# Level-weight selection in the first phase: GpSimd mask products and VectorE reductions replaced by VectorE predicated copies into pre-filled tables

A Trainium2 kernel in raw Bass, reviewed for correctness before it was run.

## The reference

~~~python
import numpy as np
import jax
import jax.numpy as jnp
def _softmax(x, axis=-1):
    return jax.nn.softmax(x, axis=axis)
def _gelu(x):
    return jax.nn.gelu(x, approximate=True)
def _silu(x):
    return jax.nn.silu(x)
def _sigmoid(x):
    return jax.nn.sigmoid(x)
def _layernorm(x, axis=-1, eps=1e-05):
    m = jnp.mean(x, axis=axis, keepdims=True)
    v = jnp.var(x, axis=axis, keepdims=True)
    return (x - m) / jnp.sqrt(v + eps)
def _scatter_add(tgt, idx, src, axis=0):
    return tgt.at[idx].add(src)
def _segment_sum(src, seg, n):
    return jax.ops.segment_sum(src, seg, n)
kernel_name = 'mk_seq_postln_d1_jaxref_r4_55e439'
def setup_inputs(seed: int=0):
    np.random.seed(seed)
    _w = jnp.asarray
    def _L0_attn_setup():
        import jax, jax.numpy as jnp
        import numpy as np
        B, T, D = (1, 512, 256)
        H, S, LV = (16, 64, 12)
        HD = D // H
        NEG = -1e+30
        def _level_matrix(length, num_levels):
            t = np.arange(length)
            xor = t[:, None] ^ t[None, :]
            lv = np.zeros((length, length), dtype=np.int32)
            for k in range(num_levels - 1):
                lv += (xor >= 1 << k).astype(np.int32)
            return jnp.asarray(lv)
        def _forward(x, Wq, Wk, Wv, Wdl, Wdt, Wout, A_log, dt_bias, Lp, ln_g, ln_b):
            Bb, Tt, Dd = x.shape
            Q = (x @ Wq.T).reshape(Bb, Tt, H, S)
            K = (x @ Wk.T).reshape(Bb, Tt, H, S)
            V = (x @ Wv.T).reshape(Bb, Tt, H, HD)
            dl = (x @ Wdl.T).reshape(Bb, Tt, H, LV)
            A = -jnp.exp(A_log)
            dt = jax.nn.softplus(x @ Wdt.T + dt_bias)
            g = A[None, None, :] * dt
            Lam = jax.nn.softplus(Lp[None, None] * dl)
            cg = jnp.cumsum(g, axis=1)
            diff = cg[:, :, None, :] - cg[:, None, :, :]
            tri = np.tril(np.ones((Tt, Tt), dtype=bool))
            decay = jnp.exp(jnp.where(tri[None, :, :, None], diff, NEG))
            levels = _level_matrix(Tt, LV)
            lam_ts = jnp.take_along_axis(Lam[:, :, :, None, :], levels[None, :, None, :, None], axis=-1)[..., 0]
            scores = jnp.einsum('bthd,bshd->bhts', Q, K) * S ** (-0.5)
            Wmat = scores * jnp.transpose(decay, (0, 3, 1, 2)) * jnp.transpose(lam_ts, (0, 2, 1, 3))
            Y = jnp.einsum('bhts,bshd->bthd', Wmat, V).reshape(Bb, Tt, H * HD)
            o = Y @ Wout.T + x
            mu = o.mean(-1, keepdims=True)
            var = ((o - mu) ** 2).mean(-1, keepdims=True)
            return (o - mu) * jax.lax.rsqrt(var + 1e-05) * ln_g + ln_b
        ks = jax.random.split(jax.random.key(seed), 8)
        n = jax.random.normal
        w = 0.02
        return {'x': n(ks[0], (B, T, D), jnp.float32), 'Wq': n(ks[1], (H * S, D), jnp.float32) * w, 'Wk': n(ks[2], (H * S, D), jnp.float32) * w, 'Wv': n(ks[3], (H * HD, D), jnp.float32) * w, 'Wdl': n(ks[4], (H * LV, D), jnp.float32) * w, 'Wdt': n(ks[5], (H, D), jnp.float32) * w, 'Wout': n(ks[6], (D, H * HD), jnp.float32) * w, 'A_log': jnp.log(jnp.arange(1, H + 1, dtype=jnp.float32)), 'dt_bias': n(ks[7], (H,), jnp.float32), 'Lp': jnp.ones((H, LV), jnp.float32), 'ln_g': jnp.ones((D,), jnp.float32), 'ln_b': jnp.zeros((D,), jnp.float32)}
    _L0_attn_in = _L0_attn_setup()
    def _L0_ffn_setup():
        import jax, jax.numpy as jnp
        import numpy as np
        from jax import lax
        T, B, I, M, O = (64, 64, 256, 256, 256)
        def _xavier(key, shape):
            fan_out, fan_in = shape
            limit = float(np.sqrt(6.0 / (fan_in + fan_out)))
            return jax.random.uniform(key, shape, jnp.float32, -limit, limit)
        key = jax.random.key(seed)
        ks = jax.random.split(key, 9)
        x = jax.random.normal(ks[0], (T, B, I), jnp.float32)
        return {'x': x, 'wf': _xavier(ks[1], (M, I)), 'uf': _xavier(ks[2], (M, M)), 'bf': jnp.zeros((M,), jnp.float32), 'wi': _xavier(ks[3], (M, I)), 'ui': _xavier(ks[4], (M, M)), 'bi': jnp.zeros((M,), jnp.float32), 'wc': _xavier(ks[5], (M, I)), 'uc': _xavier(ks[6], (M, M)), 'bc': jnp.zeros((M,), jnp.float32), 'wo': _xavier(ks[7], (O, I)), 'uo': _xavier(ks[8], (O, M)), 'bo': jnp.zeros((O,), jnp.float32), 'in_c': jnp.zeros((M,), jnp.float32)}
    _L0_ffn_in = _L0_ffn_setup()
    _d = {'L0_attn_x': _L0_attn_in['x'], 'L0_attn_Wq': _L0_attn_in['Wq'], 'L0_attn_Wk': _L0_attn_in['Wk'], 'L0_attn_Wv': _L0_attn_in['Wv'], 'L0_attn_Wdl': _L0_attn_in['Wdl'], 'L0_attn_Wdt': _L0_attn_in['Wdt'], 'L0_attn_Wout': _L0_attn_in['Wout'], 'L0_attn_A_log': _L0_attn_in['A_log'], 'L0_attn_dt_bias': _L0_attn_in['dt_bias'], 'L0_attn_Lp': _L0_attn_in['Lp'], 'L0_attn_ln_g': _L0_attn_in['ln_g'], 'L0_attn_ln_b': _L0_attn_in['ln_b'], 'L0_ffn_wf': _L0_ffn_in['wf'], 'L0_ffn_uf': _L0_ffn_in['uf'], 'L0_ffn_bf': _L0_ffn_in['bf'], 'L0_ffn_wi': _L0_ffn_in['wi'], 'L0_ffn_ui': _L0_ffn_in['ui'], 'L0_ffn_bi': _L0_ffn_in['bi'], 'L0_ffn_wc': _L0_ffn_in['wc'], 'L0_ffn_uc': _L0_ffn_in['uc'], 'L0_ffn_bc': _L0_ffn_in['bc'], 'L0_ffn_wo': _L0_ffn_in['wo'], 'L0_ffn_uo': _L0_ffn_in['uo'], 'L0_ffn_bo': _L0_ffn_in['bo'], 'L0_ffn_in_c': _L0_ffn_in['in_c']}
    _x0 = _d['L0_attn_x']
    _d['L0_attn_x'] = jax.random.normal(jax.random.fold_in(jax.random.key(seed), 1), (2, 2048, 256), dtype=_x0.dtype)
    del _x0
    return _d
def reference(L0_attn_x, L0_attn_Wq, L0_attn_Wk, L0_attn_Wv, L0_attn_Wdl, L0_attn_Wdt, L0_attn_Wout, L0_attn_A_log, L0_attn_dt_bias, L0_attn_Lp, L0_attn_ln_g, L0_attn_ln_b, L0_ffn_wf, L0_ffn_uf, L0_ffn_bf, L0_ffn_wi, L0_ffn_ui, L0_ffn_bi, L0_ffn_wc, L0_ffn_uc, L0_ffn_bc, L0_ffn_wo, L0_ffn_uo, L0_ffn_bo, L0_ffn_in_c):
    def _L0_attn_ref(x, Wq, Wk, Wv, Wdl, Wdt, Wout, A_log, dt_bias, Lp, ln_g, ln_b):
        import jax, jax.numpy as jnp
        import numpy as np
        B, T, D = (1, 512, 256)
        H, S, LV = (16, 64, 12)
        HD = D // H
        NEG = -1e+30
        def _level_matrix(length, num_levels):
            t = np.arange(length)
            xor = t[:, None] ^ t[None, :]
            lv = np.zeros((length, length), dtype=np.int32)
            for k in range(num_levels - 1):
                lv += (xor >= 1 << k).astype(np.int32)
            return jnp.asarray(lv)
        def _forward(x, Wq, Wk, Wv, Wdl, Wdt, Wout, A_log, dt_bias, Lp, ln_g, ln_b):
            Bb, Tt, Dd = x.shape
            Q = (x @ Wq.T).reshape(Bb, Tt, H, S)
            K = (x @ Wk.T).reshape(Bb, Tt, H, S)
            V = (x @ Wv.T).reshape(Bb, Tt, H, HD)
            dl = (x @ Wdl.T).reshape(Bb, Tt, H, LV)
            A = -jnp.exp(A_log)
            dt = jax.nn.softplus(x @ Wdt.T + dt_bias)
            g = A[None, None, :] * dt
            Lam = jax.nn.softplus(Lp[None, None] * dl)
            cg = jnp.cumsum(g, axis=1)
            diff = cg[:, :, None, :] - cg[:, None, :, :]
            tri = np.tril(np.ones((Tt, Tt), dtype=bool))
            decay = jnp.exp(jnp.where(tri[None, :, :, None], diff, NEG))
            levels = _level_matrix(Tt, LV)
            lam_ts = jnp.take_along_axis(Lam[:, :, :, None, :], levels[None, :, None, :, None], axis=-1)[..., 0]
            scores = jnp.einsum('bthd,bshd->bhts', Q, K) * S ** (-0.5)
            Wmat = scores * jnp.transpose(decay, (0, 3, 1, 2)) * jnp.transpose(lam_ts, (0, 2, 1, 3))
            Y = jnp.einsum('bhts,bshd->bthd', Wmat, V).reshape(Bb, Tt, H * HD)
            o = Y @ Wout.T + x
            mu = o.mean(-1, keepdims=True)
            var = ((o - mu) ** 2).mean(-1, keepdims=True)
            return (o - mu) * jax.lax.rsqrt(var + 1e-05) * ln_g + ln_b
        return _forward(x, Wq, Wk, Wv, Wdl, Wdt, Wout, A_log, dt_bias, Lp, ln_g, ln_b)
    def _L0_ffn_ref(x, wf, uf, bf, wi, ui, bi, wc, uc, bc, wo, uo, bo, in_c):
        import jax, jax.numpy as jnp
        import numpy as np
        from jax import lax
        T, B, I, M, O = (64, 64, 256, 256, 256)
        def _xavier(key, shape):
            fan_out, fan_in = shape
            limit = float(np.sqrt(6.0 / (fan_in + fan_out)))
            return jax.random.uniform(key, shape, jnp.float32, -limit, limit)
        batch = x.shape[1]
        c0 = jnp.broadcast_to(in_c, (batch, in_c.shape[0]))
        def step(c, xt):
            ft = jax.nn.sigmoid(xt @ wf.T + c @ uf.T + bf)
            it = jax.nn.sigmoid(xt @ wi.T + c @ ui.T + bi)
            gt = jnp.tanh(xt @ wc.T + c @ uc.T + bc)
            c = ft * c + it * gt
            return (c, None)
        c_final, _ = lax.scan(step, c0, x)
        h = jnp.tanh(jnp.einsum('tbi,oi->tbo', x, wo) + c_final @ uo.T + bo)
        return h
    x = L0_attn_x
    x = _layernorm(x + _L0_attn_ref(x, L0_attn_Wq, L0_attn_Wk, L0_attn_Wv, L0_attn_Wdl, L0_attn_Wdt, L0_attn_Wout, L0_attn_A_log, L0_attn_dt_bias, L0_attn_Lp, L0_attn_ln_g, L0_attn_ln_b), axis=-1)
    x = _layernorm(x + _L0_ffn_ref(x, L0_ffn_wf, L0_ffn_uf, L0_ffn_bf, L0_ffn_wi, L0_ffn_ui, L0_ffn_bi, L0_ffn_wc, L0_ffn_uc, L0_ffn_bc, L0_ffn_wo, L0_ffn_uo, L0_ffn_bo, L0_ffn_in_c), axis=-1)
    return x
_drawn_inputs = setup_inputs
def setup_inputs(seed=0):
    import zlib
    import numpy as np
    out = dict(_drawn_inputs(seed))
    spreads = {'L0_attn_Lp': (1.0, 0.2),
     'L0_attn_ln_g': (1.0, 0.2),
     'L0_attn_ln_b': (0.0, 0.1),
     'L0_ffn_bf': (0.0, 0.1),
     'L0_ffn_bi': (0.0, 0.1),
     'L0_ffn_bc': (0.0, 0.1),
     'L0_ffn_bo': (0.0, 0.1),
     'L0_ffn_in_c': (0.0, 0.1)}
    factors = {}
    for name, (base, spread) in spreads.items():
        noise = np.random.default_rng([zlib.crc32(name.encode()), seed]).standard_normal(out[name].shape)
        drawn = base * np.exp(spread * noise) if base else spread * noise
        out[name] = jnp.asarray(drawn.astype(out[name].dtype))
    for name, factor in factors.items():
        out[name] = (out[name] * factor).astype(out[name].dtype)
    return out
~~~

## The kernel before

This version passed the check below.

Parts that the change does not touch are left out, as marked.

~~~python
import numpy as np
import concourse.bass as bass
from concourse import mybir
from contextlib import ExitStack
P = 128
F32 = mybir.dt.float32
F32R = mybir.dt.float32r
ALU = mybir.AluOpType
ACT = mybir.ActivationFunctionType
AX = mybir.AxisListType
H = 16
LV = 12
NL = LV + 1
NT = 4096
NC = NT // P
CB = 16
NSG = NC // 2
NG = 4 * NC
NEG = -1.0e30
LN2_64 = 64.0 * float(np.log(2.0))
TINY = 2.0 ** -64
EPS = 1e-5
C_TRI, C_ONE, C_ID = 0, 128, 256
C_MC, C_MF, C_NC, C_NF, C_OWN, C_EPS = 384, 408, 488, 496, 512, 520
C_HALF, C_END = 521, 522
B_LP, B_BI, B_AL, B_G, B_B, B_BO = 0, 208, 416, 432, 688, 944
B_END = 1200
WF, WI, WC, UF, UI, UC, WO, UO = range(8)
def heads_of(g):
    return [8 * (g // 2) + (g % 2) + 2 * i for i in range(4)]
def bc(ap, axis, n):
    shape = list(ap.shape)
    shape.insert(axis, n)
    return ap.unsqueeze(axis).broadcast_to(shape)
STEPS = range(-17, NG + 13)
FIRST_FFN = NG + 2
def token_jobs(s):
    out = []
    for d, j in ((11, 7), (0, 0), (0, 1), (1, 2), (3, 8), (4, 3), (5, 4), (6, 5)):
# ... lines 40 to 55 left out
def misc_jobs(s):
    out = []
    if 0 <= s < NG:
# ... lines 59 to 63 left out
        if s % 4 == 2 and cc < CB - 1:
            out += [("state", ci, 0)]
    for sg, j in token_jobs(s):
        if j == 3:
            out += [("cgt", sg, 0)]
    for sg, j in token_jobs(s):
        if j == 0:
            out += [("tok", sg, 0), ("tok", sg, 1)]
    return out
MISC = {}
# ... lines 74 to 76 left out
INTER = {ci: n for n, ci in enumerate([c for c in range(NC) if c % CB])}
STATE = {ci: n for n, ci in enumerate([c for c in range(NC) if c % CB < CB - 1])}
MERGE = {ci: n for n, ci in enumerate([c for c in STATE if c % 2])}
# ... lines 80 to 90 left out
UNITS = ffn_units()
GATE = {u[1:]: n for n, u in enumerate([u for u in UNITS if u[0] == "g"])}
TURN = {u[1:]: n for n, u in enumerate([u for u in UNITS if u[0] == "t"])}
YUSE = {u: n for n, u in enumerate([u for u in UNITS if u[0] == "t" or (u[0] == "o" and u[1] < 16)])}
# ... lines 95 to 101 left out
def program(nc, x, xT, wqk, wtok, wout, wffn, cst, bcv, fv, out):
    ctx = ExitStack()
    with ctx:
        def sb(name, shape, dt=F32):
            return ctx.enter_context(nc.sbuf_tensor(name, shape, dt))
        def sem(name):
            return ctx.enter_context(nc.semaphore(name))
        banks = [ctx.enter_context(nc.psum_tensor(f"bank{i}", [P, 512], F32)) for i in range(8)]
        PB, XB, YB, MB = banks[1:3], banks[3], banks[4:6], banks[6:8]
# ... lines 111 to 114 left out
        wo = sb("wo", [P, 2, 256])
        cs = sb("cs", [P, C_END])
        bv = sb("bv", [P, B_END])
        fvs = sb("fvs", [P, 8])
# ... lines 119 to 136 left out
        first = ExitStack()
        def sb1(name, shape, dt=F32):
            return first.enter_context(nc.sbuf_tensor(name, shape, dt))
        xH, xL = [[sb1(f"{n}{i}", [P, 2, 256], F32R) for i in range(2)] for n in ("xH", "xL")]
        QT = [sb1(f"QT{i}", [P, 8, 256]) for i in range(2)]
        KT = [sb1(f"KT{i}", [P, 8, 256]) for i in range(2)]
        Kt = sb1("Kt", [P, 1024])
        V = [sb1(f"V{i}", [P, 2, 256]) for i in range(3)]
        Vw = [sb1(f"Vw{i}", [P, 2, 256]) for i in range(2)]
        pre = sb1("pre", [P, 2, 208])
        t1, t2, t3, t4, t5 = [sb1(f"t{i}", [P, 2, 208]) for i in range(1, 6)]
        ll = sb1("ll", [P, 2, 208])
        eA = sb1("eA", [P, H])
        gg = sb1("gg", [P, 2, H])
        cgt = sb1("cgt", [P, 2, 2 * H])
        ncg = [sb1(f"ncg{i}", [P, 2, H]) for i in range(2)]
        dcol = sb1("dcol", [P, 2, H])
        dv = sb1("dv", [P, 2, H])
        dec = [sb1(f"dec{i}", [P, 2, 8]) for i in range(2)]
        coef = [sb1(f"coef{i}", [P, 2, H, 4]) for i in range(2)]
        lfp = sb1("lfp", [P, 1280])
        lcp = sb1("lcp", [P, 384])
        Lf = [sb1(f"Lf{i}", [P, H, 16]) for i in range(4)]
        Lc = [sb1(f"Lc{i}", [P, H, 8]) for i in range(4)]
        X = [sb1(f"X{i}", [P, 512]) for i in range(3)]
        E = [sb1(f"E{i}", [P, 512]) for i in range(2)]
        W = [sb1(f"W{i}", [P, 512]) for i in range(2)]
        S = sb1("S", [P, 8, 4, 16])
        Sd = sb1("Sd", [P, 8, 2, 64])
        zt = sb1("zt", [P, 1024])
        zr = [sb1(f"zr{i}", [P, 256]) for i in range(2)]
        first.close()
        yH, yL = [[[sb(f"{n}{t}{i}", [P, 2, 512], F32R) for i in range(2)] for t in range(2)] for n in ("yH", "yL")]
        gb = [[sb(f"g{i}{n}", [P, 512]) for n in range(3)] for i in range(2)]
        c1 = [sb(f"c1{i}", [P, 2, 512]) for i in range(2)]
        c1H, c1L, c2H, c2L = [[sb(f"{n}{i}", [P, 2, 512], F32R) for i in range(2)] for n in ("c1H", "c1L", "c2H", "c2L")]
        cu = [sb(f"cu{i}", [P, 256]) for i in range(2)]
        hh = [sb(f"hh{i}", [P, 512]) for i in range(2)]
        st3 = sb("st3", [P, 4, 6])
        ident = cs[:, C_ID:C_ID + 128]
        c0 = fvs[:, 6:8]
        ring = [banks[0:3], [banks[3], banks[6], banks[7]]]
# ... lines 179 to 183 left out
        ov = out.rearrange("(t n p) d -> p t n d", t=2, p=P)
        l_wt, l_cst, l_wo, l_out = sem("l_wt"), sem("l_cst"), sem("l_wo"), sem("l_out")
        l_wq = [sem(f"l_wq{i}") for i in range(4)]
        l_xt = [sem(f"l_xt{i}") for i in range(3)]
        l_x = [sem(f"l_x{i}") for i in range(NSG)]
        p_tok, p_proj, p_cg = sem("p_tok"), sem("p_proj"), sem("p_cg")
        p_sc, p_xt, p_y, p_kt = sem("p_sc"), sem("p_xt"), sem("p_y"), sem("p_kt")
        p_in, p_st, p_yt, p_op = sem("p_in"), sem("p_st"), sem("p_yt"), sem("p_op")
        p_b0, p_turn, p_gate, p_o = sem("p_b0"), sem("p_turn"), sem("p_gate"), sem("p_o")
        a_wh, a_xh, a_ea, a_qk = sem("a_wh"), sem("a_xh"), sem("a_ea"), sem("a_qk")
        a_u, a_l1, a_lw, a_ln = sem("a_u"), sem("a_l1"), sem("a_lw"), sem("a_ln")
        a_dv, a_dec, a_coef = sem("a_dv"), sem("a_dec"), sem("a_coef")
        a_e, a_sd, a_yt = sem("a_e"), sem("a_sd"), sem("a_yt")
        a_wf, a_c0, a_yh, a_g = sem("a_wf"), sem("a_c0"), sem("a_yh"), sem("a_g")
        a_c1, a_c2, a_hh = sem("a_c1"), sem("a_c2"), sem("a_hh")
        d_own, d_wl, d_xl, d_pre, d_abs = sem("d_own"), sem("d_wl"), sem("d_xl"), sem("d_pre"), sem("d_abs")
        d_gg, d_tm, d_ll, d_vw, d_L = sem("d_gg"), sem("d_tm"), sem("d_ll"), sem("d_vw"), sem("d_L")
        d_w, d_zr, d_S = sem("d_w"), sem("d_zr"), sem("d_S")
        d_yf, d_oo, d_mv1, d_nn, d_mv2, d_x2 = [sem(n) for n in ("d_yf", "d_oo", "d_mv1", "d_nn", "d_mv2", "d_x2")]
        d_b0, d_y, d_c1, d_c2 = sem("d_b0"), [sem("d_y0"), sem("d_y1")], sem("d_c1"), sem("d_c2")
        d_c2l, d_mv3, d_out = sem("d_c2l"), sem("d_mv3"), sem("d_out")
        g_own, g_wl, g_sd0, g_x, g_prod = sem("g_own"), sem("g_wl"), sem("g_sd0"), sem("g_x"), sem("g_prod")
        g_rs1, g_x1, g_rs2 = sem("g_rs1"), sem("g_x1"), sem("g_rs2")
        g_wf, g_c0, g_c1l, g_c2l, g_hh, g_rs3 = [sem(n) for n in ("g_wf", "g_c0", "g_c1l", "g_c2l", "g_hh", "g_rs3")]
        m_free = [sem("m_free0"), sem("m_free1")]
        def wcol(n, mt=None):
            return slice(256 * n + 128 * mt, 256 * n + 128 * mt + 128) if mt is not None else slice(256 * n, 256 * n + 256)
        block = ctx.enter_context(nc.Block())
        @block.sync
        def _(e):
            def load_xt(sg):
                e.dma_start(xt[sg % 3][:, :, :], kt(xT)[:, :, 256 * sg:256 * sg + 256]).then_inc(l_xt[sg % 3], 16)
            e.dma_start(wt0, kt(wtok)).then_inc(l_wt, 16)
            load_xt(0)
            for o, i in ((cs, cst), (bv, bcv), (fvs, fv)):
                e.dma_start(o[:, :], i).then_inc(l_cst, 16)
            for i in (0, 2, 1, 3):
                for k in range(2):
                    c = slice(512 * i, 512 * i + 512)
                    e.dma_start(w0[k][:, c], kt(wqk)[:, k, c]).then_inc(l_wq[i], 16)
            load_xt(1)
            for sg in range(NSG):
# ... lines 226 to 247 left out
        def _(e):
# ... lines 249 to 269 left out
            def turn_x(G):
                e.wait_ge(g_x, G + 1)
                if G:
                    e.wait_ge(a_e, G)
# ... lines 274 to 335 left out
            def decays(sg):
# ... lines 337 to 339 left out
                g2 = gg[:, :, :].rearrange("p c h -> p (c h)")
                mm(MB[m][:, 0:32], cs[:, C_TRI:C_TRI + 128], g2)
                mm(MB[m][:, 32:64], cs[:, C_ONE:C_ONE + 128], g2).then_inc(p_cg, 1)
            def tokens(sg):
                b = sg % 2
# ... lines 345 to 353 left out
            def project(sg, j):
# ... lines 355 to 358 left out
                if sg == 0:
                    for low, v in ((d_wl, {0: 3, 2: 5}), (g_wl, {1: 2, 3: 4})):
                        if m0 // 4 in v:
                            e.wait_ge(low, v[m0 // 4])
# ... lines 363 to 441 left out
            for s in STEPS:
# ... lines 443 to 456 left out
                if 0 <= s < NG:
                    turn_x(s)
                for sg, j in token_jobs(s):
                    if j == 3:
                        decays(sg)
                for sg, j in project_jobs(s):
                    project(sg, j)
                for sg, j in token_jobs(s):
                    if j == 0:
                        tokens(sg)
# ... lines 467 to 476 left out
        def _(e):
# ... lines 478 to 490 left out
            def project(sg, j):
# ... lines 492 to 498 left out
                if sg == 1 and j == 0:
                    e.wait_ge(d_wl, 5)
                    e.wait_ge(g_wl, 4)
                if sg >= 2 and j == 0:
                    e.wait_ge(p_sc, 8 * (sg - 2) + 8)
# ... lines 504 to 507 left out
            def tokens(sg, j):
# ... lines 509 to 526 left out
                if j == 4:
                    e.wait_ge(d_ll, sg + 1)
                    if sg >= 2:
                        m, u = MISC["state", max(c for c in STATE if c < 2 * sg - 2), 0]
# ... lines 531 to 539 left out
                    act(coef[b][:, :, :, :].rearrange("p c h b -> p (c h) b"),
                        ll[:, :, :].rearrange("p c (h l) -> p (c h) l", l=NL)[:, :, 8:12], ACT.Exp).then_inc(a_coef, 1)
            def exps(G):
                ci, g, i = G // 4, G % 4, G % 2
                sg, c, b = ci // 2, ci % 2, (ci // 2) % 2
                e.wait_ge(p_xt, G + 1)
                if g == 0 and c == 0:
                    e.wait_ge(d_ll, sg + 1)
                if G >= 2:
                    e.wait_ge(d_w, G - 1)
# ... lines 550 to 560 left out
            def state(ci):
# ... lines 562 to 567 left out
                if ci == 0:
                    e.wait_ge(g_sd0, 1)
                if ci in INTER:
                    e.wait_ge(p_in, 2 * INTER[ci] + 2)
# ... lines 572 to 629 left out
            for s in STEPS:
# ... lines 631 to 641 left out
                if s == NG - 4:
                    act(c0H[:, :, :], bc(c0, 2, 128), ACT.Copy).then_inc(a_c0, 1)
                for sg, j in project_jobs(s):
                    project(sg, j)
# ... lines 646 to 649 left out
                if (ci := chunk_at(s, 7)) is not None:
                    turn_y(ci)
                for sg, j in token_jobs(s):
                    tokens(sg, j)
                for u in units_at(s):
# ... lines 655 to 661 left out
        def _(e):
# ... lines 663 to 673 left out
            def weights(G):
# ... lines 675 to 677 left out
                if G >= 2:
                    e.wait_ge(p_y, G - 1)
                tt(W[i][:, :], PB[i][:, :], E[i][:, :], ALU.mult).then_inc(d_w, 1)
            def inter(ci):
                nonlocal made
                cc, sg, c, b = ci % CB, ci // 2, ci % 2, (ci // 2) % 2
                nb = cc.bit_length()
# ... lines 685 to 691 left out
                for e2 in range(2):
                    m, u = MISC["inter", ci, e2]
                    e.wait_ge(p_in, 2 * INTER[ci] + e2 + 1)
                    for h in range(2):
                        zv = zt[:, n * e2:n * e2 + n].rearrange("p (q e n) -> p q e n", q=4, e=2)[:, :, h, :]
                        zsrc = MB[m][:, :].rearrange("p (q n) -> p q n", q=4)[:, :, 16 * nb * h:16 * nb * h + 16 * nb]
                        z = tt(zv.rearrange("p q (b d) -> p q b d", d=16), zsrc.rearrange("p q (b d) -> p q b d", d=16),
                               bc(coef[b][:, c, 8 * e2 + h:8 * e2 + 8:2, 0:nb], 3, 16), ALU.mult)
                        if h == 0:
                            z.then_inc(d_own, 1)
# ... lines 702 to 710 left out
                e.tensor_reduce(zr[ci % 2][:, :].rearrange("p (h d) -> p h d", d=16),
                                zt[:, 0:16 * nb * 16].rearrange("p (h b d) -> p h d b", h=H, d=16), AX.X,
                                ALU.add).then_inc(d_zr, 1)
            def state(ci):
                nonlocal made
                cc, sg, c, b = ci % CB, ci // 2, ci % 2, (ci // 2) % 2
                nb, z = cc.bit_length(), ((cc + 1) & -(cc + 1)).bit_length() - 1
# ... lines 718 to 721 left out
                if nb:
                    s3 = S[:, :, 0:nb, :].rearrange("p q b d -> p q (b d)")
                    tt(s3, s3, bc(dec[b][:, c, :], 2, 16 * nb), ALU.mult).then_inc(d_own, 1)
                    made += 1
                    e.wait_ge(d_own, made)
                e.wait_ge(p_st, STATE[ci] + 1)
                for e2 in range(2):
# ... lines 729 to 732 left out
                    else:
                        i = tt(S[r, :, z, :], src, S[r, :, 0, :], ALU.add)
                    if e2 == 0:
                        i.then_inc(d_own, 1)
# ... lines 737 to 740 left out
                for l in range(1, z):
                    tt(S[:, :, z, :], S[:, :, z, :], S[:, :, l, :], ALU.add).then_inc(d_own, 1)
                    made += 1
                    e.wait_ge(d_own, made)
# ... lines 745 to 747 left out
            def out_proj(ci):
                nonlocal made
                e.wait_ge(p_op, ci + 1)
                if ci % 2 == 0:
                    e.wait_ge(l_x[ci // 2], 16)
                tt(oo[:, :], YB[ci % 2][:, 0:256], xs[:, ci, :], ALU.add).then_inc(d_oo, 1)
                e.wait_ge(d_oo, ci + 1)
                e.bn_stats(st1[:, :], oo[:, :]).then_inc(d_own, 1)
# ... lines 756 to 758 left out
            def gather(ci):
# ... lines 760 to 762 left out
                if ci % CB:
                    e.wait_ge(d_zr, INTER[ci] + 1)
                    tt(yf[:, :], YB[ci % 2][:, 0:256], zr[ci % 2][:, :], ALU.add).then_inc(d_yf, 1)
                else:
                    e.tensor_copy(yf[:, :], YB[ci % 2][:, 0:256]).then_inc(d_yf, 1)
            def normalise(ci):
                nonlocal made
                e.wait_ge(g_rs1, ci + 1)
                if ci:
                    e.wait_ge(g_x1, ci)
                stt(nn[:, :], oo[:, :], mv1[:, 0:1], bv[:, B_G:B_G + 256], ALU.subtract, ALU.mult).then_inc(d_own, 1)
                made += 1
                e.wait_ge(d_own, made)
                stt(nn[:, :], nn[:, :], rs1[:, 0:1], bv[:, B_B:B_B + 256], ALU.mult, ALU.add).then_inc(d_nn, 1)
            def outer_stats(ci):
                nonlocal made
                e.wait_ge(g_x1, ci + 1)
                e.bn_stats(st2[:, :], x1[:, :]).then_inc(d_own, 1)
# ... lines 781 to 783 left out
            def outer_norm(ci):
                e.wait_ge(g_rs2, ci + 1)
                e.tensor_scalar(xs[:, ci, :], x1[:, :], mv2[:, 0:1], rs2[:, 0:1], ALU.subtract, ALU.mult).then_inc(d_x2, 1)
            def tokens(sg, j):
                nonlocal made
                b = sg % 2
                if j == 0:
                    for c in range(2):
                        m, u = MISC["tok", sg, c]
                        e.wait_ge(p_tok, 2 * sg + c + 1)
                        tt(pre[:, c, :], MB[m][:, 256:464], bv[:, B_LP:B_LP + 208], ALU.mult).then_inc(d_pre, 1)
                if j == 1:
                    e.wait_ge(d_pre, 2 * sg + 2)
                    tt(pre[:, :, :], pre[:, :, :], bc(bv[:, B_BI:B_BI + 208], 1, 2), ALU.add).then_inc(d_own, 1)
                    made += 1
                    e.wait_ge(d_own, made)
                    stt(t1[:, :, :], pre[:, :, :], -1.0, pre[:, :, :], ALU.mult, ALU.max).then_inc(d_abs, 1)
                if j == 2:
                    e.wait_ge(a_u, sg + 1)
                    e.tensor_scalar(t1[:, :, :], t2[:, :, :], 1.0, None, ALU.add).then_inc(d_own, 1)
                    made += 1
                    e.wait_ge(d_own, made)
                    stt(t5[:, :, :], t1[:, :, :], -1.0, t2[:, :, :], ALU.add, ALU.subtract).then_inc(d_own, 1)
                    made += 1
                    e.wait_ge(d_own, made)
                    e.wait_ge(a_lw, sg + 1)
                    tt(t4[:, :, :], t4[:, :, :], t5[:, :, :], ALU.mult).then_inc(d_own, 1)
                    made += 1
                    e.wait_ge(d_own, made)
                    tt(t3[:, :, :], t3[:, :, :], t4[:, :, :], ALU.subtract).then_inc(d_own, 1)
                    made += 1
                if j == 8:
                    e.wait_ge(d_own, made)
                    stt(t3[:, :, :], pre[:, :, :], 0.0, t3[:, :, :], ALU.max, ALU.add).then_inc(d_own, 1)
                    made += 1
                    sp4 = t3[:, :, :].rearrange("p c (h l) -> p c h l", l=NL)
                    e.wait_ge(d_own, made)
                    if sg == 0:
                        e.wait_ge(a_ea, 1)
                    stt(gg[:, :, :], sp4[:, :, :, LV], -1.0, bc(eA[:, :], 1, 2), ALU.mult, ALU.mult).then_inc(d_gg, 1)
                    e.tensor_scalar(t1[:, :, :], t3[:, :, :], TINY, None, ALU.max).then_inc(d_tm, 1)
                    e.tensor_scalar(t4[:, :, :], pre[:, :, :], LN2_64, 0.0, ALU.add, ALU.min).then_inc(d_own, 1)
                    made += 1
                if j == 3:
                    m, u = MISC["cgt", sg, 0]
                    e.wait_ge(p_cg, sg + 1)
                    if sg:
                        e.wait_ge(a_dec, 2 * sg)
                    e.tensor_copy(cgt[:, :, :].rearrange("p a n -> p (a n)"), MB[m][:, 0:64]).then_inc(m_free[m], 1)
                if j == 4:
                    m, u = MISC["cgt", sg, 0]
                    cg = cgt[:, 0, :].rearrange("p (c h) -> p c h", c=2)
                    tot = cgt[:, 1, :].rearrange("p (c h) -> p c h", c=2)
                    e.wait_ge(m_free[m], u + 1)
                    e.wait_ge(a_ln, sg + 1)
                    if sg >= 1:
                        e.wait_ge(g_prod, 2 * sg)
                        e.wait_ge(a_coef, sg)
                    if sg >= 2:
                        e.wait_ge(a_e, 8 * (sg - 2) + 8)
                    e.tensor_scalar(ncg[b][:, :, :], cg, -1.0, None, ALU.mult).then_inc(d_own, 1)
                    tt(dcol[:, :, :], tot, cg, ALU.subtract).then_inc(d_own, 1)
                    made += 2
                    e.wait_ge(d_own, made)
                    tt(t2[:, :, :], t2[:, :, :], t4[:, :, :], ALU.add).then_inc(d_own, 1)
                    made += 1
                    e.wait_ge(d_own, made)
                    tt(ll[:, :, :].rearrange("p c (h l) -> p (c h) l", l=NL),
                       t2[:, :, :].rearrange("p c (h l) -> p (c h) l", l=NL), bc(cgt[:, 0, :], 2, NL),
                       ALU.add).then_inc(d_ll, 1)
                if j == 5:
                    e.wait_ge(a_dv, sg + 1)
                    for c in range(2):
                        m, u = MISC["tok", sg, c]
                        e.wait_ge(m_free[m], u + 1)
                    if sg >= 2:
                        e.wait_ge(p_st, STATE[max(c for c in STATE if c < 2 * sg - 2)] + 1)
                    tt(Vw[b][:, :, :].rearrange("p c (h d) -> p (c h) d", h=H),
                       V[sg % 3][:, :, :].rearrange("p c (h d) -> p (c h) d", h=H),
                       bc(dv[:, :, :].rearrange("p c h -> p (c h)"), 2, 16), ALU.mult).then_inc(d_vw, 1)
            def reduce_levels(ci):
                nonlocal made
                n = ci % 4
                e.wait_ge(g_prod, ci + 1)
                if ci >= 4:
                    e.wait_ge(g_x, 4 * (ci - 4) + 4)
                e.tensor_reduce(Lf[n][:, :, :], lfp[:, :].rearrange("p (h s l) -> p h s l", h=H, s=16), AX.X,
                                ALU.add).then_inc(d_own, 1)
                e.tensor_reduce(Lc[n][:, :, :], lcp[:, :].rearrange("p (h s l) -> p h s l", h=H, s=8), AX.X,
                                ALU.add).then_inc(d_own, 1)
                made += 2
                e.wait_ge(d_own, made)
                tt(Lf[n][:, :, :], Lf[n][:, :, :], bc(cs[:, C_NF:C_NF + 16], 1, H), ALU.add).then_inc(d_L, 1)
                tt(Lc[n][:, :, :], Lc[n][:, :, :], bc(cs[:, C_NC:C_NC + 8], 1, H), ALU.add).then_inc(d_L, 1)
            def first_bias():
                nonlocal made
                e.wait_ge(p_y, NG)
                e.wait_ge(a_e, NG)
                e.wait_ge(g_x, NG)
                e.wait_ge(p_b0, 1)
                d0, d1 = [t[:, :].rearrange("p (n t) -> p n t", t=128) for t in (hh[0], cu[0])]
                tt(d0, banks[0][:, :].rearrange("p (n t) -> p n t", t=128), bc(ident, 1, 4), ALU.mult).then_inc(d_own, 1)
                tt(d1, banks[1][:, 0:256].rearrange("p (n t) -> p n t", t=128), bc(ident, 1, 2), ALU.mult).then_inc(d_own, 1)
                made += 2
                bv0 = b0[:, :, :].rearrange("p m n -> p n m")
                e.wait_ge(d_own, made)
                e.tensor_reduce(bv0[:, 0:2, :], d0.rearrange("p (n m) t -> p n m t", m=2), AX.X, ALU.add).then_inc(d_own, 1)
                e.tensor_reduce(bv0[:, 2:3, :], d1.rearrange("p (n m) t -> p n m t", m=2), AX.X, ALU.add).then_inc(d_own, 1)
                made += 2
                e.wait_ge(d_own, made)
                b0f = b0[:, :, :].rearrange("p m n -> p (m n)")
                tt(b0f, b0f, fvs[:, 0:6], ALU.add).then_inc(d_b0, 1)
            def turn_block(blk, t):
                i = blk % 2
# ... lines 898 to 900 left out
            def gates(blk, t, mt):
                nonlocal made
                i, y, idx = mt, blk % 2, GATE[blk, t, mt]
                e.wait_ge(a_g, 3 * idx + 3)
                tt(gb[i][1][:, :], gb[i][1][:, :], gb[i][2][:, :], ALU.mult).then_inc(d_own, 1)
                made += 1
                if t == 0:
                    e.wait_ge(d_own, made)
                    if blk >= 2:
                        e.wait_ge(g_c1l, 2 * (blk - 2) + mt + 1)
                        e.wait_ge(d_c2, 2 * (blk - 2) + 2)
                    stt(c1[y][:, mt, :], gb[i][0][:, :], c0[:, mt:mt + 1], gb[i][1][:, :], ALU.mult,
                        ALU.add).then_inc(d_c1, 1)
                else:
                    tt(gb[i][0][:, :], gb[i][0][:, :], c1[y][:, mt, :], ALU.mult).then_inc(d_own, 1)
                    made += 1
                    e.wait_ge(d_own, made)
                    tt(gb[i][1][:, :], gb[i][0][:, :], gb[i][1][:, :], ALU.add).then_inc(d_c2, 1)
                    if blk == 3:
                        e.wait_ge(a_c2, 2 * blk + mt + 1)
                        tt(c2L[y][:, mt, :], gb[i][1][:, :], c2H[y][:, mt, :], ALU.subtract).then_inc(d_c2l, 1)
            def outputs(n):
# ... lines 923 to 925 left out
                if n >= 2:
                    e.wait_ge(d_y[1], YUSE["o", n - 2] + 1)
                tt(cu[i][:, :], Ba[:, 0:256], bv[:, B_BO:B_BO + 256], ALU.add).then_inc(d_y[0], 1)
                h3 = hh[i][:, :].rearrange("p (t n) -> p t n", t=2)
                e.wait_ge(p_o, 2 * n + 2)
                e.wait_ge(d_y[0], use + 1)
                if n >= 2:
                    e.wait_ge(g_hh, n - 1)
                tt(h3, Bb[:, :].rearrange("p (t n) -> p t n", t=2), bc(cu[i][:, :], 1, 2), ALU.add).then_inc(d_y[1], 1)
            def out_stats(n):
                nonlocal made
                i = n % 2
                e.wait_ge(g_hh, n + 1)
                for t in range(2):
                    e.bn_stats(st3[:, 2 * i + t, :], xs[:, n + 16 * t, :]).then_inc(d_own, 1)
                    made += 1
                e.wait_ge(d_own, made)
                for t in range(2):
                    e.bn_aggr(mv3[:, n + 16 * t, :], st3[:, 2 * i + t, :]).then_inc(d_mv3, 1)
            def out_norm(n):
                nonlocal made
                e.wait_ge(g_rs3, n + 1)
                e.tensor_scalar(xs[:, n, :], xs[:, n, :], mv3[:, n, 0:1], rs3[:, n:n + 1], ALU.subtract,
                                ALU.mult).then_inc(d_own, 1)
                made += 1
                n += 16
                e.tensor_scalar(xs[:, n, :], xs[:, n, :], mv3[:, n, 0:1], rs3[:, n:n + 1], ALU.subtract,
                                ALU.mult).then_inc(d_out, 1)
            e.wait_ge(a_wh, 1)
            tt(wtL[:, :, :], wt0, wtH[:, :, :], ALU.subtract).then_inc(d_wl, 1)
            split_x(0)
            e.wait_ge(l_cst, 48)
            for s in STEPS:
                if 0 <= s - 1 < NG:
                    weights(s - 1)
                if (sg := split_x_at(s)) is not None:
                    split_x(sg)
                if s in (-15, -14):
                    i = 2 * (s + 15)
                    c = slice(512 * i, 512 * i + 512)
                    for k in range(2):
                        e.wait_ge(a_wh, 2 + i + k)
                        tt(wL[:, k, c], w0[k][:, c], wH[:, k, c], ALU.subtract).then_inc(d_wl, 1)
                if s == FIRST_FFN:
                    first_bias()
                for u in units_at(s):
                    if u[0] == "g":
                        gates(*u[1:])
                    elif u[0] == "t":
                        turn_block(*u[1:])
                    else:
                        if u[1] < 16:
                            outputs(u[1])
                        if 0 <= u[1] - 1 < 16:
                            out_stats(u[1] - 1)
                        if 0 <= u[1] - 2 < 16:
                            out_norm(u[1] - 2)
                if 0 <= s < NG and s % 4 == 1 and s // 4 in INTER:
                    inter(s // 4)
                if 0 <= s < NG and s % 4 == 2 and s // 4 in STATE:
                    state(s // 4)
                if (ci := chunk_at(s, 8)) is not None:
                    out_proj(ci)
                for sg, j in token_jobs(s):
                    tokens(sg, j)
                if (ci := chunk_at(s, 5)) is not None:
                    gather(ci)
                if (ci := chunk_at(s, 9)) is not None:
                    normalise(ci)
                if (ci := chunk_at(s, 10)) is not None:
                    outer_stats(ci)
                if (ci := chunk_at(s, 12)) is not None:
                    outer_norm(ci)
                for sg, j in token_jobs(s):
                    if j in (5, 7):
                        reduce_levels(2 * sg + (j - 5) // 2)
        @block.gpsimd
        def _(e):
            made = 0
            def tt(o, a, b, op):
                return e.tensor_tensor(o, a, b, op)
            def exponents(G):
                nonlocal made
                ci, g, i = G // 4, G % 4, G % 3
                h0 = heads_of(g)[0]
                x4 = X[i][:, :].rearrange("p (h b s) -> p h b s", h=4, b=8)
                if g == 0:
                    e.wait_ge(d_L, 2 * ci + 2)
                if G >= 3:
                    e.wait_ge(p_xt, G - 2)
                tt(x4, bc(Lf[ci % 4][:, h0:h0 + 7:2, :], 2, 8),
                   cs[:, C_OWN:C_OWN + 8].unsqueeze(1).unsqueeze(3).broadcast_to([P, 4, 8, 16]), ALU.mult).then_inc(g_own, 1)
                made += 1
                e.wait_ge(g_own, made)
                tt(x4, x4, bc(Lc[ci % 4][:, h0:h0 + 7:2, :], 3, 16), ALU.add).then_inc(g_x, 1)
            def products(sg, c):
                nonlocal made
                l3 = ll[:, c, :].rearrange("p (h l) -> p h l", l=NL)
                if c == 0:
                    e.wait_ge(d_ll, sg + 1)
                if 2 * sg + c:
                    e.wait_ge(d_L, 2 * (2 * sg + c))
                tt(lfp[:, :].rearrange("p (h s l) -> p h s l", h=H, s=16), bc(l3[:, :, 0:5], 2, 16),
                   bc(cs[:, C_MF:C_MF + 80].rearrange("p (s l) -> p s l", l=5), 1, H), ALU.mult).then_inc(g_own, 1)
                made += 1
                e.wait_ge(g_own, made)
                tt(lcp[:, :].rearrange("p (h s l) -> p h s l", h=H, s=8), bc(l3[:, :, 5:8], 2, 8),
                   bc(cs[:, C_MC:C_MC + 24].rearrange("p (s l) -> p s l", l=3), 1, H), ALU.mult).then_inc(g_prod, 1)
            def root(rs, lr, var, done):
                nonlocal made
                n = list(var.shape)[1]
                tt(lr, var, cs[:, C_EPS:C_EPS + 1].broadcast_to([P, n]), ALU.add).then_inc(g_own, 1)
                made += 1
                e.wait_ge(g_own, made)
                tt(rs, lr, cs[:, C_HALF:C_HALF + 1].broadcast_to([P, n]), ALU.pow).then_inc(done, 1)
            def gates(blk, t, mt):
                y = blk % 2
                if t == 0:
                    e.wait_ge(a_c1, 2 * blk + mt + 1)
                    if blk >= 2 and mt == 0:
                        e.wait_ge(p_gate, 3 * GATE[blk - 2, 1, 1] + 3)
                    tt(c1L[y][:, mt, :], c1[y][:, mt, :], c1H[y][:, mt, :], ALU.subtract).then_inc(g_c1l, 1)
                elif blk < 3:
                    e.wait_ge(a_c2, 2 * blk + mt + 1)
                    if blk >= 2 and mt == 0:
                        e.wait_ge(p_o, 2 * (4 * (blk - 2) + 4))
                    tt(c2L[y][:, mt, :], gb[mt][1][:, :], c2H[y][:, mt, :], ALU.subtract).then_inc(g_c2l, 1)
            def outputs(n):
                e.wait_ge(a_hh, n + 1)
                dst = xs[:, n:n + 17:16, :]
                tt(dst, dst, hh[n % 2][:, :].rearrange("p (t n) -> p t n", t=2), ALU.add).then_inc(g_hh, 1)
            e.memset(Sd[:, :, :, :], 0.0).then_inc(g_sd0, 1)
            e.wait_ge(l_cst, 48)
            for s in STEPS:
                if s == -11:
                    for n, i in enumerate((1, 3)):
                        c = slice(512 * i, 512 * i + 512)
                        for k in range(2):
                            e.wait_ge(a_wh, 6 + 2 * n + k)
                            tt(wL[:, k, c], w0[k][:, c], wH[:, k, c], ALU.subtract).then_inc(g_wl, 1)
                if 0 <= s - NG + 8 < 8:
                    n = s - NG + 8
                    e.wait_ge(a_wf, n + 1)
                    tt(wL[:, :, wcol(n)], xt[n % 3][:, :, :], wH[:, :, wcol(n)], ALU.subtract).then_inc(g_wf, 1)
                if s == NG - 4:
                    e.wait_ge(a_c0, 1)
                    tt(c0L[:, :, :], bc(c0, 2, 128), c0H[:, :, :], ALU.subtract).then_inc(g_c0, 1)
                for u in units_at(s):
                    if u[0] == "g":
                        gates(*u[1:])
                    elif u[0] == "o":
                        if u[1] < 16:
                            outputs(u[1])
                        if 0 <= u[1] - 1 < 16:
                            n = u[1] - 1
                            e.wait_ge(d_mv3, 2 * n + 2)
                            root(rs3[:, n:n + 17:16], lr3[:, n:n + 17:16], mv3[:, n:n + 17:16, 1], g_rs3)
                if 0 <= s + 2 < NG:
                    exponents(s + 2)
                if (ci := chunk_at(s, 8)) is not None:
                    e.wait_ge(d_mv1, ci + 1)
                    root(rs1[:, :], lr1[:, :], mv1[:, 1:2], g_rs1)
                for sg, j in token_jobs(s):
                    if j in (5, 7):
                        products(sg, (j - 5) // 2)
                if (ci := chunk_at(s, 9)) is not None:
                    e.wait_ge(d_nn, ci + 1)
                    if ci % 2 == 0:
                        e.wait_ge(l_x[ci // 2], 16)
                    tt(x1[:, :], nn[:, :], xs[:, ci, :], ALU.add).then_inc(g_x1, 1)
                if (ci := chunk_at(s, 10)) is not None:
                    e.wait_ge(d_mv2, ci + 1)
                    root(rs2[:, :], lr2[:, :], mv2[:, 1:2], g_rs2)
def constants():
    c = np.zeros((P, C_END), np.float32)
    t = np.arange(P)
    c[:, C_TRI:C_TRI + 128] = t[:, None] <= t[None, :]
    c[:, C_ONE:C_ONE + 128] = 1.0
    c[:, C_ID:C_ID + 128] = np.eye(P)
    def level(a, b):
        v = a ^ b
        return int(v).bit_length()
    for p in range(P):
        for b in range(8):
            k = p // 16
            if b < k:
                c[p, C_MC + 3 * b + level(k, b) - 1] = 1.0
            if b > k:
                c[p, C_NC + b] = NEG
            if b == k:
                c[p, C_OWN + b] = 1.0
        for s in range(16):
            if s <= p % 16:
                c[p, C_MF + 5 * s + level(p % 16, s)] = 1.0
            else:
                c[p, C_NF + s] = NEG
    c[:, C_EPS] = EPS
    c[:, C_HALF] = -0.5
    return c
def kernel(**a):
# ... lines 1126 to 1129 left out
    x = np.ascontiguousarray(f["x"].reshape(NT, 256))
    dlt = np.concatenate([f["Wdl"].reshape(H, LV, 256), f["Wdt"].reshape(H, 1, 256)], 1).reshape(H * NL, 256)
    lp = np.concatenate([f["Lp"], np.ones((H, 1), np.float32)], 1).reshape(-1)
    bi = np.concatenate([np.zeros((H, LV), np.float32), f["dt_bias"].reshape(H, 1)], 1).reshape(-1)
# ... lines 1134 to 1149 left out
    aps = [nc.dram_tensor("in_" + k, v.shape, F32, kind="ExternalInput").ap() for k, v in data.items()]
    aps.append(nc.dram_tensor("out_0", (NT, 256), F32, kind="ExternalOutput").ap())
# ... lines 1152 to 1155 left out
~~~

## The change

The causal level tables `Lf` and `Lc` were built by multiplying every level by a 0/1 mask on GpSimd, reducing over levels on VectorE, and then adding a -1e30 mask. Each kept entry takes exactly one level, so the new code fills the tables once with the additive mask and then overwrites the kept entries with one `copy_predicated` per level. This removes `lfp`, `lcp`, `g_prod` and two large GpSimd instructions per chunk. It also shortens the VectorE work.

~~~diff
--- before.py
+++ after.py
@@ -4,8 +4,9 @@
 from contextlib import ExitStack
 P = 128
 F32 = mybir.dt.float32
 F32R = mybir.dt.float32r
+I32 = mybir.dt.int32
 ALU = mybir.AluOpType
 ACT = mybir.ActivationFunctionType
 AX = mybir.AxisListType
 H = 16
@@ -153,10 +154,10 @@
         dcol = sb1("dcol", [P, 2, H])
         dv = sb1("dv", [P, 2, H])
         dec = [sb1(f"dec{i}", [P, 2, 8]) for i in range(2)]
         coef = [sb1(f"coef{i}", [P, 2, H, 4]) for i in range(2)]
-        lfp = sb1("lfp", [P, 1280])
-        lcp = sb1("lcp", [P, 384])
+        mf = sb1("mf", [P, 5, 16], I32)
+        mc = sb1("mc", [P, 3, 8], I32)
         Lf = [sb1(f"Lf{i}", [P, H, 16]) for i in range(4)]
         Lc = [sb1(f"Lc{i}", [P, H, 8]) for i in range(4)]
         X = [sb1(f"X{i}", [P, 512]) for i in range(3)]
         E = [sb1(f"E{i}", [P, 512]) for i in range(2)]
@@ -201,9 +202,9 @@
         d_w, d_zr, d_S = sem("d_w"), sem("d_zr"), sem("d_S")
         d_yf, d_oo, d_mv1, d_nn, d_mv2, d_x2 = [sem(n) for n in ("d_yf", "d_oo", "d_mv1", "d_nn", "d_mv2", "d_x2")]
         d_b0, d_y, d_c1, d_c2 = sem("d_b0"), [sem("d_y0"), sem("d_y1")], sem("d_c1"), sem("d_c2")
         d_c2l, d_mv3, d_out = sem("d_c2l"), sem("d_mv3"), sem("d_out")
-        g_own, g_wl, g_sd0, g_x, g_prod = sem("g_own"), sem("g_wl"), sem("g_sd0"), sem("g_x"), sem("g_prod")
+        g_own, g_wl, g_sd0, g_x = sem("g_own"), sem("g_wl"), sem("g_sd0"), sem("g_x")
         g_rs1, g_x1, g_rs2 = sem("g_rs1"), sem("g_x1"), sem("g_rs2")
         g_wf, g_c0, g_c1l, g_c2l, g_hh, g_rs3 = [sem(n) for n in ("g_wf", "g_c0", "g_c1l", "g_c2l", "g_hh", "g_rs3")]
         m_free = [sem("m_free0"), sem("m_free1")]
         def wcol(n, mt=None):
@@ -836,9 +837,9 @@
                     tot = cgt[:, 1, :].rearrange("p (c h) -> p c h", c=2)
                     e.wait_ge(m_free[m], u + 1)
                     e.wait_ge(a_ln, sg + 1)
                     if sg >= 1:
-                        e.wait_ge(g_prod, 2 * sg)
+                        e.wait_ge(d_L, 4 * sg)
                         e.wait_ge(a_coef, sg)
                     if sg >= 2:
                         e.wait_ge(a_e, 8 * (sg - 2) + 8)
                     e.tensor_scalar(ncg[b][:, :, :], cg, -1.0, None, ALU.mult).then_inc(d_own, 1)
@@ -860,22 +861,21 @@
                         e.wait_ge(p_st, STATE[max(c for c in STATE if c < 2 * sg - 2)] + 1)
                     tt(Vw[b][:, :, :].rearrange("p c (h d) -> p (c h) d", h=H),
                        V[sg % 3][:, :, :].rearrange("p c (h d) -> p (c h) d", h=H),
                        bc(dv[:, :, :].rearrange("p c h -> p (c h)"), 2, 16), ALU.mult).then_inc(d_vw, 1)
-            def reduce_levels(ci):
-                nonlocal made
-                n = ci % 4
-                e.wait_ge(g_prod, ci + 1)
+            def pick_levels(ci):
+                n, c = ci % 4, ci % 2
+                l3 = ll[:, c, :].rearrange("p (h l) -> p h l", l=NL)
+                if c == 0:
+                    e.wait_ge(d_ll, ci // 2 + 1)
                 if ci >= 4:
                     e.wait_ge(g_x, 4 * (ci - 4) + 4)
-                e.tensor_reduce(Lf[n][:, :, :], lfp[:, :].rearrange("p (h s l) -> p h s l", h=H, s=16), AX.X,
-                                ALU.add).then_inc(d_own, 1)
-                e.tensor_reduce(Lc[n][:, :, :], lcp[:, :].rearrange("p (h s l) -> p h s l", h=H, s=8), AX.X,
-                                ALU.add).then_inc(d_own, 1)
-                made += 2
-                e.wait_ge(d_own, made)
-                tt(Lf[n][:, :, :], Lf[n][:, :, :], bc(cs[:, C_NF:C_NF + 16], 1, H), ALU.add).then_inc(d_L, 1)
-                tt(Lc[n][:, :, :], Lc[n][:, :, :], bc(cs[:, C_NC:C_NC + 8], 1, H), ALU.add).then_inc(d_L, 1)
+                for l in range(5):
+                    x = e.copy_predicated(Lf[n][:, :, :], bc(mf[:, l, :], 1, H), bc(l3[:, :, l], 2, 16))
+                x.then_inc(d_L, 1)
+                for l in range(3):
+                    x = e.copy_predicated(Lc[n][:, :, :], bc(mc[:, l, :], 1, H), bc(l3[:, :, 5 + l], 2, 8))
+                x.then_inc(d_L, 1)
             def first_bias():
                 nonlocal made
                 e.wait_ge(p_y, NG)
                 e.wait_ge(a_e, NG)
@@ -954,8 +954,15 @@
             e.wait_ge(a_wh, 1)
             tt(wtL[:, :, :], wt0, wtH[:, :, :], ALU.subtract).then_inc(d_wl, 1)
             split_x(0)
             e.wait_ge(l_cst, 48)
+            e.tensor_copy(mf[:, :, :], cs[:, C_MF:C_MF + 80].rearrange("p (s l) -> p l s", l=5)).then_inc(d_own, 1)
+            e.tensor_copy(mc[:, :, :], cs[:, C_MC:C_MC + 24].rearrange("p (s l) -> p l s", l=3)).then_inc(d_own, 1)
+            for n in range(4):
+                e.tensor_copy(Lf[n][:, :, :], bc(cs[:, C_NF:C_NF + 16], 1, H)).then_inc(d_own, 1)
+                e.tensor_copy(Lc[n][:, :, :], bc(cs[:, C_NC:C_NC + 8], 1, H)).then_inc(d_own, 1)
+            made += 10
+            e.wait_ge(d_own, made)
             for s in STEPS:
                 if 0 <= s - 1 < NG:
                     weights(s - 1)
                 if (sg := split_x_at(s)) is not None:
@@ -997,9 +1004,9 @@
                 if (ci := chunk_at(s, 12)) is not None:
                     outer_norm(ci)
                 for sg, j in token_jobs(s):
                     if j in (5, 7):
-                        reduce_levels(2 * sg + (j - 5) // 2)
+                        pick_levels(2 * sg + (j - 5) // 2)
         @block.gpsimd
         def _(e):
             made = 0
             def tt(o, a, b, op):
@@ -1017,21 +1024,8 @@
                    cs[:, C_OWN:C_OWN + 8].unsqueeze(1).unsqueeze(3).broadcast_to([P, 4, 8, 16]), ALU.mult).then_inc(g_own, 1)
                 made += 1
                 e.wait_ge(g_own, made)
                 tt(x4, x4, bc(Lc[ci % 4][:, h0:h0 + 7:2, :], 3, 16), ALU.add).then_inc(g_x, 1)
-            def products(sg, c):
-                nonlocal made
-                l3 = ll[:, c, :].rearrange("p (h l) -> p h l", l=NL)
-                if c == 0:
-                    e.wait_ge(d_ll, sg + 1)
-                if 2 * sg + c:
-                    e.wait_ge(d_L, 2 * (2 * sg + c))
-                tt(lfp[:, :].rearrange("p (h s l) -> p h s l", h=H, s=16), bc(l3[:, :, 0:5], 2, 16),
-                   bc(cs[:, C_MF:C_MF + 80].rearrange("p (s l) -> p s l", l=5), 1, H), ALU.mult).then_inc(g_own, 1)
-                made += 1
-                e.wait_ge(g_own, made)
-                tt(lcp[:, :].rearrange("p (h s l) -> p h s l", h=H, s=8), bc(l3[:, :, 5:8], 2, 8),
-                   bc(cs[:, C_MC:C_MC + 24].rearrange("p (s l) -> p s l", l=3), 1, H), ALU.mult).then_inc(g_prod, 1)
             def root(rs, lr, var, done):
                 nonlocal made
                 n = list(var.shape)[1]
                 tt(lr, var, cs[:, C_EPS:C_EPS + 1].broadcast_to([P, n]), ALU.add).then_inc(g_own, 1)
@@ -1084,11 +1078,8 @@
                     exponents(s + 2)
                 if (ci := chunk_at(s, 8)) is not None:
                     e.wait_ge(d_mv1, ci + 1)
                     root(rs1[:, :], lr1[:, :], mv1[:, 1:2], g_rs1)
-                for sg, j in token_jobs(s):
-                    if j in (5, 7):
-                        products(sg, (j - 5) // 2)
                 if (ci := chunk_at(s, 9)) is not None:
                     e.wait_ge(d_nn, ci + 1)
                     if ci % 2 == 0:
                         e.wait_ge(l_x[ci // 2], 16)
~~~

## The check

The check is the build for the chip, then a run in the instruction-level simulator with its race detector on. The run must end, and the outputs must be finite and agree with the reference within bounds. The ways it can end:

A. it passes
B. a data race: two accesses to the same memory (SBUF, PSUM or DRAM) that nothing orders, a PSUM bank conflict among them
C. a semaphore race: a wait that different increments can meet, or an increment or clear that is not ordered with a wait and can change what the wait sees
D. deadlock or hang: instructions wait on each other for ever, whether the build finds the cycle, the simulator stops, or the run times out
E. NaN or inf turns up in an output or on the way
F. wrong values: finite, but they differ from the reference by more than the check allows
G. a read of memory that was never written or still holds another tile's data, or an access out of bounds
H. the build refuses the kernel: no space, an operand or instruction that the hardware rules do not allow, or a check of the builder such as low-precision accumulation
I. the chip stops the program with an error

## The review, before the run

**Same-engine overlap in `pick_levels` (least trusted).** Five `copy_predicated` calls write all of `Lf[n]`, then three write all of `Lc[n]`. No wait stands between them, and only the last of each group carries `x.then_inc(d_L, 1)`. Two things must hold.
- Overlapping VectorE writes must count as ordered by the in-order queue. The masks are disjoint, so the chain only needs earlier predicated writes to survive. If the instruction counts as reading its destination, or a same-engine write after write needs a semaphore, the detector reports it.
- The last copy's increment must stand for the earlier ones. TensorE already relies on this in `decays`: the first `mm` has no increment and the second has `.then_inc(p_cg, 1)`. ScalarE, VectorE and GpSimd queues are strict FIFO (Trainium skill, "PSUM — Partial Sum Buffer").

The hazard measured on the chip is a read after a write (Trainium skill, "VectorE: DVE Perf Modes"). The visible self-waits that are actually needed in this program are of that kind. No copy here takes as an operand what the previous copy wrote.

**Mask initialisation.** The ten `tensor_copy` calls follow `e.wait_ge(l_cst, 48)`, which matches three DMAs of 16. Each increments `d_own`. `made += 10` and the wait then order the masks and table fills before the first pick.

**`d_L` counts.** Each chunk adds 2, as before. GpSimd waits `2 * ci + 2`. In `j == 4`, `e.wait_ge(d_L, 4 * sg)` needs all chunks through `2*sg-1`, which is 2·2·sg. The `j == 7` pick of the previous `sg` sits at offset 11-8=3, before offset 5, so there is no self-deadlock. The wait also protects `ll` from being overwritten while it is read.

**Reuse of `Lf[n]`/`Lc[n]`.** `e.wait_ge(g_x, 4 * (ci - 4) + 4)` waits for all four exponent groups of the previous user. `exponents` waits for `g_own` before the instruction that increments `g_x`, so both reads are covered.

**`ll` to picks.** For even chunks the wait is `d_ll >= ci // 2 + 1`. The odd chunk follows in program order on the same engine. Safe.

**Values.** For `s <= p % 16` exactly one of five levels is set, so the entry is rewritten every time the slot is reused. Other entries keep `NEG`. For `Lc`, `b < k` has one of three levels, `b == k` has no mask and keeps 0, and `b > k` keeps `NEG`. This equals the old sum plus mask.

**Shapes and dtypes.** `(s l) -> l s` matches `C_MF + 5*s + level` and `C_MC + 3*b + level - 1`. All operands are [128,16,16] or [128,16,8] and start at partition 0. The masks are exact 0 or 1 in int32. The int32 predicate and the broadcast patterns are a small build risk.

**Storage reuse.** `lfp` and `lcp` took 6656 bytes and the masks take 416, so later first-phase tensors move down 6240 bytes and overlap the FFN tensors differently.
- Counting from the first-phase base, W is now 85856–89952, S 89952–92000 and Sd 92000–96096. `cu[0]` (86016) lands on W[0]. `hh[0]` (88064–90112) lands on W[1] and S. `hh[1]` and `st3` reach S and Sd.
- `first_bias` waits for `p_y` NG, which covers W. The last S and Sd uses feed `inter(31)`, whose `p_in` VectorE has already waited on.
- `c1L[1]` now covers the masks and part of `Lf[0]`. `c2H`/`c2L` cover `Lf`, `Lc`, `X` and `E`. The FFN writes follow the `g_x`, `a_e` and `p_y` waits of `first_bias`.

**Removed GpSimd work.** Every visible use of `g_prod` is gone, and `exponents` keeps its own `d_L` wait. No other visible ordering relied on `products`. PSUM use is unchanged.

The only open point is the unsynchronised predicated chain. In-order writes with no read of the previous result are more likely to be accepted than not.

Chances: A 0.55, B 0.30, C 0.02, D 0.02, E 0.01, F 0.03, G 0.01, H 0.05, I 0.01.

Forecast: A

## The result

The version failed with a data race.

~~~text
RaceCondition: Single-core race (core 0)
WRITE(Lf0) without proper synchronization with prior op WRITE(Lf0) which is DVE instruction #40, but this WRITE is only synchronized with DVE instructions through #37.
Prior Instruction I-8665 : DVE CopyPredicated wait:S[d_ll]>=1 out=[dt.float32@Lf0_set:[[256, 128], [1, 256]]] in=[dt.int32@mf_set:[[80, 128], [0, 16], [1, 16]], dt.float32@ll_set:[[416, 128], [13, 16], [0, 16]]] 
Current Instruction I-8666 : DVE CopyPredicated out=[dt.float32@Lf0_set:[[256, 128], [1, 256]]] in=[dt.int32@mf_set+16:[[80, 128], [0, 16], [1, 16]], dt.float32@ll_set+1:[[416, 128], [13, 16], [0, 16]]] 
~~~

## The repair

A later version passed the same check. Against the failing version:

~~~diff
--- before.py
+++ after.py
@@ -857,30 +857,37 @@
                     for c in range(2):
                         m, u = MISC["tok", sg, c]
                         e.wait_ge(m_free[m], u + 1)
                     if sg >= 2:
                         e.wait_ge(p_st, STATE[max(c for c in STATE if c < 2 * sg - 2)] + 1)
                     tt(Vw[b][:, :, :].rearrange("p c (h d) -> p (c h) d", h=H),
                        V[sg % 3][:, :, :].rearrange("p c (h d) -> p (c h) d", h=H),
                        bc(dv[:, :, :].rearrange("p c h -> p (c h)"), 2, 16), ALU.mult).then_inc(d_vw, 1)
             def pick_levels(ci):
+                nonlocal made
                 n, c = ci % 4, ci % 2
                 l3 = ll[:, c, :].rearrange("p (h l) -> p h l", l=NL)
                 if c == 0:
                     e.wait_ge(d_ll, ci // 2 + 1)
                 if ci >= 4:
                     e.wait_ge(g_x, 4 * (ci - 4) + 4)
                 for l in range(5):
-                    x = e.copy_predicated(Lf[n][:, :, :], bc(mf[:, l, :], 1, H), bc(l3[:, :, l], 2, 16))
-                x.then_inc(d_L, 1)
-                for l in range(3):
-                    x = e.copy_predicated(Lc[n][:, :, :], bc(mc[:, l, :], 1, H), bc(l3[:, :, 5 + l], 2, 8))
-                x.then_inc(d_L, 1)
+                    e.copy_predicated(Lf[n][:, :, :], bc(mf[:, l, :], 1, H), bc(l3[:, :, l], 2, 16)).then_inc(
+                        d_L if l == 4 else d_own, 1)
+                    if l < 4:
+                        made += 1
+                    if l < 3:
+                        e.copy_predicated(Lc[n][:, :, :], bc(mc[:, l, :], 1, H), bc(l3[:, :, 5 + l], 2, 8)).then_inc(
+                            d_L if l == 2 else d_own, 1)
+                        if l < 2:
+                            made += 1
+                    if l < 4:
+                        e.wait_ge(d_own, made)
             def first_bias():
                 nonlocal made
                 e.wait_ge(p_y, NG)
                 e.wait_ge(a_e, NG)
                 e.wait_ge(g_x, NG)
                 e.wait_ge(p_b0, 1)
                 d0, d1 = [t[:, :].rearrange("p (n t) -> p n t", t=128) for t in (hh[0], cu[0])]
                 tt(d0, banks[0][:, :].rearrange("p (n t) -> p n t", t=128), bc(ident, 1, 4), ALU.mult).then_inc(d_own, 1)
                 tt(d1, banks[1][:, 0:256].rearrange("p (n t) -> p n t", t=128), bc(ident, 1, 2), ALU.mult).then_inc(d_own, 1)
~~~

## Which parts matter

Each of these was run through the same check:

- only the part of the repair at lines 866 to 866 (from `n, c = ci % 4, ci % 2`) of the failing version: failed with a data race, as before

## Why

**The fault.** `pick_levels` issues five VectorE writes over the same table in a row:

`x = e.copy_predicated(Lf[n][:, :, :], bc(mf[:, l, :], 1, H), bc(l3[:, :, l], 2, 16))`

Nothing stands between them. The only increment comes after the loop, in `x.then_inc(d_L, 1)`, on the fifth copy. The first four therefore signal nothing, and the second to fifth wait for nothing.

**How the message comes about.** The prior instruction reads `mf_set` at offset 0 and `ll_set` at offset 0, which is `l = 0`. It carries `wait:S[d_ll]>=1`. That wait is issued only for `c == 0`, with value `ci // 2 + 1`, so `ci = 0` and `n = 0`: the first call. The current instruction reads `mf_set+16` and `ll_set+1`, which is `l = 1`, and shows no wait.

Both list their output as `[[256, 128], [1, 256]]`, that is, all 256 elements of `Lf0` on 128 partitions. The check compares access patterns and not mask contents. The disjoint masks that make the arithmetic right thus give no order.

The prior write is DVE instruction #40. The current one is ordered only behind #37, because no semaphore tells VectorE that #40 finished. Program order on one engine does not count as order here. The fault appears on the first pair of the first chunk. The `Lc` chain of three copies has the same form; the run stopped before it could be reported.

**The repair.** Each copy now has its own increment. Every copy but the last of its table adds to `d_own`, and the last adds to `d_L`. A wait closes each trip with `l < 4`: `e.wait_ge(d_own, made)`.

| `l` | `Lf` copy adds to | `Lc` copy adds to | wait on `d_own` |
|---|---|---|---|
| 0 | `d_own` | `d_own` | yes |
| 1 | `d_own` | `d_own` | yes |
| 2 | `d_own` | `d_L` | yes |
| 3 | `d_own` | none | yes |
| 4 | `d_L` | none | no |

Per chunk that is 6 on `d_own`, matched by `made` rising by 4 in the `Lf` branch and 2 in the `Lc` branch, and still 2 on `d_L`. Consumers that wait for `2 * ci + 2` or `4 * sg` keep their thresholds. Before each copy, the previous copy into the same table has been waited for. When the last copy signals `d_L`, the earlier ones are known to be complete. This supplies the missing order and does not hide the access from the checker.

**What the other lines do.** Line 866 to 866 alone, the added `nonlocal made`, failed as before. It orders nothing; it is needed only because the repair updates `made` inside the function. Interleaving the `Lf` and `Lc` copies lets one wait serve both chains, so four waits do instead of six. Two separate chains with a wait after each non-final copy should also pass (not run).

**What is not settled.** The evidence does not show which instruction is #37. It also does not show whether the reader on GpSimd would have been reported next, since `d_L` came only from the last copy of each group. The increments and waits of the repair were run only together with the rest.

## On a chip

The evidence does not settle whether a chip would go wrong. The Trainium skill, "VectorE: DVE Perf Modes", reports measured stale data for a same-engine read after a write with no semaphore, but nothing shown measures a write after a write. The tool lists the destination only as an output; if the hardware also reads it to merge unselected elements, a hazard of that measured kind might apply and could lose a picked level.

## The review in hindsight

The review named the exact place as least trusted and gave B 0.30, but forecast A.

The step that went wrong is "The visible self-waits that are actually needed in this program are of that kind", meaning read after write, taken as a sign that a write after a write needs no wait. The printed code gives reason to doubt that. In `j == 4` VectorE runs `e.wait_ge(d_L, 4 * sg)` before it rewrites `ll`, and only VectorE increments `d_L`. That is a self-wait for a write after a read, and the review itself says it "protects `ll` from being overwritten while it is read". `gates` does the same for `c1` with `e.wait_ge(d_c2, 2 * (blk - 2) + 2)`, and `outputs` for `cu` with `e.wait_ge(d_y[1], YUSE["o", n - 2] + 1)`. These three waits are not shown to be needed: in `gates`, for one, the `d_own` wait after the read of `c1` already gives the order. Still, an author who writes a same-engine wait even for those cases gives some reason to expect that overlapping writes need it too.

The comparison with `decays` was made for the second condition, that the last increment stands for the earlier ones, which the result does not test. It lends nothing to the first condition: the two `mm` calls there write disjoint columns, 0:32 and 32:64, while every copy here names the whole of `Lf[n]`. Disjoint masks are not disjoint access patterns. The counts of `d_L`, the mask algebra and the slot reuse were consistent with the repaired version's pass.

## What to carry to other kernels

When one VectorE instruction is replaced by a chain whose output patterns overlap, check every adjacent pair for a wait or an explicit drain, on that single engine too; this race detector reported write after write on VectorE. In this check the predicate mask did not narrow the access: compare the full output pattern, not the elements the mask lets through. Before arguing that queue order is enough, look for self-waits in the passing code that protect something other than a read after a write; finding none does not show that queue order is enough.
